# A change to a kernel

A Trainium2 kernel in raw Bass. Each change is traced through the code before it is run; then its result is given, and at the end why.

## The inputs

From the reference program:

~~~python
kernel_name = 'mk_audio_tower_d2_tok_audfeat1024_r4_2c8c79'
~~~

The reference program's inputs, by name, type and shape:

~~~text
x: float32 [16, 256, 256]
L0_attn_Wq: float32 [16, 16, 256]
L0_attn_bq: float32 [16, 16]
L0_attn_Wk: float32 [16, 16, 256]
L0_attn_bk: float32 [16, 16]
L0_attn_Wv: float32 [16, 16, 256]
L0_attn_bv: float32 [16, 16]
L0_ffn_gate_w: bfloat16 [32, 256]
L0_ffn_bias: float32 [32]
L0_ffn_W1: bfloat16 [32, 256, 128]
L0_ffn_W3: bfloat16 [32, 256, 128]
L0_ffn_W2: bfloat16 [32, 128, 256]
L0_ffn_sw1: bfloat16 [128, 256]
L0_ffn_sw3: bfloat16 [128, 256]
L0_ffn_sw2: bfloat16 [256, 128]
L1_attn_Qw: float32 [256, 256]
L1_attn_Kw: float32 [256, 256]
L1_attn_Vw: float32 [256, 256]
L1_ffn_router_w: float32 [8, 256]
L1_ffn_w1: float32 [8, 256, 1024]
L1_ffn_w2: float32 [8, 1024, 256]
~~~

## The kernel

This version passes the check below. Parts that the changes do not touch are left out, as marked.

~~~python
from contextlib import ExitStack, nullcontext
import concourse.bass as bass
from concourse import mybir
ALU = mybir.AluOpType
ACT = mybir.ActivationFunctionType
AX = mybir.AxisListType
F32 = mybir.dt.float32
F32R = mybir.dt.float32r
BF16 = mybir.dt.bfloat16
U32 = mybir.dt.uint32
I32 = mybir.dt.int32
P = 128
# ... lines 13 to 16 left out
HEADS, HEAD = 16, 16
GROUPS = 4
# ... lines 19 to 30 left out
        self.nc, self.made, self.half = nc, {}, ""
# ... lines 32 to 38 left out
        self.made, self.half = {}, "_2"
# ... lines 40 to 43 left out
        self.par = const % 2
    def lap(self):
        return self.const // 2 if self.loop is None else self.loop + self.const // 2
    def made(self, eng, sem, per=1, n=None):
        eng.wait_ge(sem, self.t * per + (per if n is None else n))
    def before(self, eng, sem, back, per=1, n=None):
        if self.const >= back:
            eng.wait_ge(sem, (self.t - back) * per + (per if n is None else n))
        else:
            assert self.loop is None
# ... lines 54 to 59 left out
    def at(loop, const):
        def tile_at(lag):
            c = const - lag
            if loop is None and not 0 <= c < tiles:
                return None
            return Tile(loop, c)
        return tile_at
# ... lines 67 to 73 left out
def settle(eng, sem):
    eng.sem_inc(sem, 1)
# ... lines 76 to 88 left out
        self.S = Sems(nc)
    def sb(self, name, shape, dt, ctx=None):
        return (ctx or self.ctx).enter_context(self.nc.sbuf_tensor(name, shape, dt))
def allocate(k):
    nc, sb = k.nc, k.sb
    k.psum = k.ctx.enter_context(nc.psum_tensor("psum", [P, 8, 512], F32))
    k.bank = [k.psum[:, i] for i in range(8)]
# ... lines 96 to 99 left out
    k.before = sb("before", [P, P], BF16)
# ... lines 101 to 110 left out
    k.stats = sb("stats", [P, 2, 6], F32)
    k.agg = sb("agg", [P, 2, 2], F32)
# ... lines 113 to 124 left out
    k.count0 = sb("count0", [P, 2, E0], BF16)
    k.count1 = sb("count1", [P, E1], BF16)
    k.first_ctx = ExitStack()
    k.zhi, k.zlo = (sb(n, [P, KD, TOKENS], F32R, k.first_ctx) for n in ("zhi", "zlo"))
    k.table0 = nc.dram_tensor("table0", (E0 * CAP0 + P, 2), U32).ap()
    k.table1 = nc.dram_tensor("table1", (E1 * STRIDE1 + P, 2), U32).ap()
    k.z0 = nc.dram_tensor("z0", (TOKENS + PAD0, D), F32).ap()
    k.z1 = nc.dram_tensor("z1", (TOKENS + PAD, D), F32).ap()
    k.acc = nc.dram_tensor("acc", (TOKENS + PAD0, D), F32).ap()
def setup(k):
    nc, S, io = k.nc, k.S, k.io
    n0, n1 = (E0 * CAP0 + P) // P, (E1 * STRIDE1 + P) // P
    with nullcontext(k.tiles) as ctx:
        rows0 = k.sb("rows0", [P, n0], I32, ctx)
        rows1 = k.sb("rows1", [P, n1], I32, ctx)
        low0 = k.sb("low0", [P, n0], I32, ctx)
        low1 = k.sb("low1", [P, n1], I32, ctx)
        init0 = k.sb("init0", [P, n0, 2], U32, ctx)
        init1 = k.sb("init1", [P, n1, 2], U32, ctx)
        rowi = k.sb("rowi", [P, 1], I32, ctx)
        block = k.block
        @block.sync
        def _(sp):
            sp.wait_ge(S("init_made"), 2 + QV)
            sp.dma_start(k.table0.rearrange("(p c) w -> p (c w)", p=P),
                         init0[:].rearrange("p c w -> p (c w)")).then_inc(S("tables_set"), 16)
            sp.dma_start(k.table1.rearrange("(p c) w -> p (c w)", p=P),
                         init1[:].rearrange("p c w -> p (c w)")).then_inc(S("tables_set"), 16)
        @block.gpsimd
        def _(pool):
            pool.memset(k.ident[:], 0.0).then_inc(S("filled"), 1)
            pool.memset(k.causal[:], 0.0).then_inc(S("filled"), 1)
            pool.memset(k.ones_bf[:], 1.0).then_inc(S("filled"), 1)
            pool.memset(k.zeros[:], 0.0)
            pool.memset(k.nhalf[:], -0.5)
            pool.memset(k.eps[:, 0:1], 0.0)
            pool.memset(k.eps[:, 1:2], EPS)
            pool.wait_ge(S("filled"), 3)
            pool.affine_select(out=k.ident[:], in_=k.ident[:], compare_op=ALU.not_equal, fill=1.0, base=0,
                               pattern=[[-1, P]], channel_multiplier=1).then_inc(S("ident_made"), 1)
            pool.affine_select(out=k.causal[:], in_=k.causal[:], compare_op=ALU.is_ge, fill=MASKED, base=0,
                               pattern=[[-1, P]], channel_multiplier=1)
            pool.affine_select(out=k.before[:], in_=k.ones_bf[:], compare_op=ALU.is_gt, fill=0.0, base=0,
                               pattern=[[1, P]], channel_multiplier=-1)
            pool.iota(k.ids[:], pattern=[[P, TILES]], base=0, channel_multiplier=1)
            pool.iota(rowi[:], pattern=[[0, 1]], base=0, channel_multiplier=1).then_inc(S("iotas"), 1)
            pool.iota(rows0[:], pattern=[[1, n0]], base=0, channel_multiplier=n0).then_inc(S("iotas"), 1)
            pool.iota(rows1[:], pattern=[[1, n1]], base=0, channel_multiplier=n1).then_inc(S("iotas"), 1)
            for out, base, step, mult in ((k.iota_e, 0, 1, 0), (k.pidx, 0, 0, 1), (k.trash0, E0 * CAP0, 0, 1),
                                          (k.trash1, E1 * STRIDE1, 0, 1)):
                pool.iota(out[:], pattern=[[step, out.shape[1]]], base=base, channel_multiplier=mult,
                          allow_small_or_imprecise_dtypes=True)
            done(pool, S("setup_done"))
        @block.vector
        def _(dve):
            dve.wait_ge(S("iotas"), 3)
            dve.memset(init0[:].bitcast(F32), 0.0).then_inc(S("init_zero"), 1)
            dve.memset(init1[:].bitcast(F32), 0.0).then_inc(S("init_zero"), 1)
            dve.tensor_scalar(low0[:], rows0[:], PAD0 - 1, None, ALU.bitwise_and).then_inc(S("low_made"), 1)
            dve.tensor_scalar(low1[:], rows1[:], PAD - 1, None, ALU.bitwise_and).then_inc(S("low_made"), 1)
            dve.tensor_scalar(k.of_head_i[:], rowi[:], HEAD.bit_length() - 1, QV - 1, ALU.logical_shift_right,
                              ALU.bitwise_and).then_inc(S("low_made"), 1)
            dve.wait_ge(S("init_zero"), 2)
            dve.wait_ge(S("low_made"), 3)
            dve.tensor_scalar(init0[:, :, 0], low0[:], float(TOKENS), None, ALU.add).then_inc(S("init_made"), 1)
            dve.tensor_scalar(init1[:, :, 0], low1[:], float(TOKENS), None, ALU.add).then_inc(S("init_made"), 1)
            for o in range(QV):
                dve.tensor_scalar(k.of_head[:, o:o + 1], k.of_head_i[:], float(o), None, ALU.is_equal
                                  ).then_inc(S("init_made"), 1)
            dve.wait_ge(S("ident_made"), 1)
            dve.tensor_copy(k.ident_bf[:], k.ident[:])
            done(dve, S("setup_done"))
def token_attention(k):
    nc, S = k.nc, k.S
    with nullcontext(k.tiles) as ctx:
        sb = lambda n, s, d: k.sb("ta_" + n, s, d, ctx)
        bank = k.bank
        xin, xT = sb("xin", [P, 2, D], F32), sb("xT", [P, 2, KD, P], F32)
        mx, shift = sb("mx", [P, 2], F32), sb("shift", [P, 2], F32)
        probs, total, recip = sb("probs", [P, 2, P], F32), sb("total", [P, 2], F32), sb("recip", [P, 2], F32)
# ... lines 205 to 211 stand in the diff
                if t := at(0):
                    t.before(sp, S("ta_xT_turned"), 2)
                    sp.dma_start(xin[:, t.par], k.io["x"][t.t, ::2, :]).then_inc(S(f"ta_xin{t.par}"), 16)
                    sp.dma_start(k.h[:, t.t, :], k.io["x"][t.t, ::2, :]).then_inc(S(f"ta_xin{t.par}"), 16)
            steps(sp, body, TILES, DEPTH, FIRST)
            sp.wait_ge(S("tables_set"), 32)
        @block.tensor
        def _(pe):
            pe.wait_ge(S("setup_done"), 2)
            warm(pe, k, bank[6], 16)
            def body(at):
                if t := at(0):
                    pe.wait_ge(S(f"ta_xin{t.par}"), t.lap() * 32 + 32)
                    t.before(pe, S("ta_xT"), 2)
                    for c in range(KD):
                        mm = pe.transpose(bank[t.par][:, c * P:(c + 1) * P], xin[:, t.par, c * P:(c + 1) * P], k.ident[:])
                    mm.then_inc(S("ta_xT_turned"), 1)
                if t := at(1):
                    t.made(pe, S("ta_xT"))
                    t.before(pe, S("ta_probs"), 2)
                    for c in range(KD):
                        mm = pe.matmul(bank[2 + t.par][:, 0:P], xT[:, t.par, c], xT[:, t.par, c], start=c == 0, stop=c == KD - 1)
                    mm.then_inc(S("ta_scores"), 1)
                if t := at(2):
                    t.made(pe, S("ta_probs"))
                    t.before(pe, S("ta_pT"), 2)
                    pe.transpose(bank[4 + t.par][:, 0:P], probs[:, t.par], k.ident[:]).then_inc(S("ta_pT_turned"), 1)
                if t := at(3):
                    t.made(pe, S("ta_pT"))
                    t.before(pe, S("ta_h"), 2)
                    pe.matmul(bank[6 + t.par][:, 0:D], pT[:, t.par], k.h[:, t.t, :], start=True, stop=True).then_inc(S("ta_out"), 1)
            steps(pe, body, TILES, DEPTH, FIRST)
        @block.scalar
        def _(act):
            act.wait_ge(S("setup_done"), 2)
            act.dma_start(k.wqkv[:], k.io["wqkv"]).then_inc(S("weights_loaded"), 16)
            act.dma_start(k.bqk[:], k.io["bqk"]).then_inc(S("weights_loaded"), 16)
            act.dma_start(k.bv[:], k.io["bv"].partition_broadcast(P)).then_inc(S("weights_loaded"), 16)
            act.dma_start(k.gate_bf[:], k.io["gate"]).then_inc(S("weights_loaded"), 16)
            act.dma_start(k.bias[:], k.io["bias"].partition_broadcast(P)).then_inc(S("weights_loaded"), 16)
            act.dma_start(k.router[:], k.io["router"]).then_inc(S("weights_loaded"), 16)
            act.dma_start(k.wqkv1[:], k.io["wqkv1"]).then_inc(S("weights_loaded"), 16)
            act.dma_start(k.shared_bf[:], k.io["shared"]).then_inc(S("weights_loaded"), 16)
            act.preload_act_table(ACT.Exp)
            def body(at):
                if t := at(0):
                    t.made(act, S("ta_xT_turned"))
                    t.before(act, S("ta_scores"), 2)
                    act.copy(xT[:, t.par].rearrange("p c q -> p (c q)"), bank[t.par][:, 0:D]).then_inc(S("ta_xT"), 1)
                if t := at(1):
                    t.made(act, S("ta_shift"))
                    t.before(act, S("ta_pT_turned"), 2)
                    act.activation(probs[:, t.par], bank[2 + t.par][:, 0:P], ACT.Exp, bias=shift[:, t.par:t.par + 1],
                                   scale=scale, accum_out=total[:, t.par:t.par + 1]).then_inc(S("ta_probs"), 1)
            steps(act, body, TILES, DEPTH, FIRST)
        @block.vector
        def _(dve):
            dve.wait_ge(S("setup_done"), 2)
            def body(at):
                if t := at(1):
# ... lines 272 to 302 stand in the diff
            dve.wait_ge(S("weights_loaded"), 128)
            dve.tensor_copy(k.gate[:], k.gate_bf[:])
            dve.tensor_copy(k.shared[:], k.shared_bf[:])
        @block.gpsimd
        def _(pool):
            pool.wait_ge(S("setup_done"), 2)
            with pool.Fori(0, TILES) as t:
                pool.wait_ge(S("ta_ve"), t + 1)
                pool.tensor_tensor(k.rstd[:, bass.ds(t, 1)], k.mv[:, t, 1:2], k.nhalf[:], ALU.pow)
def head_attention(k):
    nc, S = k.nc, k.S
    with nullcontext(k.tiles) as ctx:
        sb = lambda n, s, d: k.sb("ha_" + n, s, d, ctx)
        bank = k.bank
        z, zT = sb("z", [P, 2, D], F32), sb("zT", [P, 2, KD, P], F32)
        q = [sb(f"q{o}", [P, 2, 2, P], F32) for o in range(QV)]
        kT = sb("kT", [P, 2, 2, P], F32)
        v = sb("v", [P, 2, HEADS, HEAD + 1], F32)
        bqm = sb("bqm", [P, QV, 2], F32)
        mx, shift = sb("mx", [P, 2, HEADS], F32), sb("shift", [P, 2, HEADS], F32)
        probs = sb("probs", [P, 2, HEADS * P], F32)
        pT = sb("pT", [P, GROUPS, 4 * P], F32)
        recip, o = sb("recip", [P, 2, HEADS, 1], F32), sb("o", [P, 2, D], F32)
        z2, z2T = sb("z2", [P, 2, D], F32), sb("z2T", [P, 2, KD, P], F32)
        eg, s1 = sb("eg", [P, 2, E0], F32), sb("s1", [P, 2, E0], F32)
        gate, biased = sb("gate", [P, 2, E0], F32), sb("biased", [P, 2, E0], F32)
        top, topi = sb("top", [P, 2, 8], F32), sb("topi", [P, 2, 8], U32)
        choice = sb("choice", [P, 2, K0], F32)
        onehot, picked = sb("onehot", [P, 2, K0, E0], F32), sb("picked", [P, 2, K0, E0], F32)
        ranked = sb("ranked", [P, 2, K0, E0], F32)
        chosen = sb("chosen", [P, 2, E0], BF16)
        w, wsum, wr = sb("w", [P, 2, K0], F32), sb("wsum", [P, 2, 2], F32), sb("wr", [P, 2, 1], F32)
        rank, kept = sb("rank", [P, 2, K0], F32), sb("kept", [P, 2, K0], F32)
        slot, slot2 = sb("slot", [P, 2, K0], F32), sb("slot2", [P, 2, K0], F32)
        to = sb("to", [P, 2, K0], U32)
        pay = sb("pay", [P, 2, K0, 2], U32)
        B_ZT, B_Q, B_S, B_PT, B_O, B_K = 0, 1, 2, 4, 6, 7
        DEPTH, FIRST = 5, 8
        scale = HEAD ** -0.5
        wq, wk, wv = (k.wqkv[:, n] for n in range(3))
        block = k.block
        @block.tensor
        def _(pe):
            join(pe, S("ta_done"), 4)
            def scores(t, g):
                b = bank[B_S + g % 2]
                if g >= 2:
                    t.made(pe, S("ha_probs"), 4, g - 1)
                else:
                    t.before(pe, S("ha_probs"), 1, 4, g + 3)
                if g == 0:
                    t.made(pe, S("ha_q"), QV)
                    t.made(pe, S("ha_k"), 2)
                rows = slice(g // 2 * QROWS, (g // 2 + 1) * QROWS)
                for n in range(4):
                    mm = pe.matmul(b[:, n * P:(n + 1) * P], q[2 * (g % 2) + n % 2][rows, t.par, n // 2], kT[rows, t.par, n // 2],
                                   start=n == 0, stop=False, skip_group_check=True)
                    yield
                mm = pe.matmul(b[:].rearrange("p (n q) -> p n q", n=4), k.ident_bf[:], bc(k.causal[:].unsqueeze(1), [P, 4, P]),
                               start=False, stop=True, skip_group_check=True)
                mm.then_inc(S("ha_scores"), 1)
                yield
            def turn_probs(t, g):
                t.made(pe, S("ha_probs"), 4, g + 1)
                if g >= 2:
                    t.made(pe, S("ha_pT"), 4, g - 1)
                else:
                    t.before(pe, S("ha_pT"), 1, 4, g + 3)
                for n in range(4):
                    c = (4 * g + n) * P
                    mm = pe.transpose(bank[B_PT + g % 2][:, n * P:(n + 1) * P], probs[:, t.par, c:c + P], k.ident[:])
                mm.then_inc(S("ha_pT_turned"), 1)
            def weigh(t, g):
                t.made(pe, S("ha_pT"), 4, g + 1)
                if g == 0:
                    t.made(pe, S("ha_v"))
                    t.before(pe, S("ha_o"), 1)
                for n in range(4):
                    head = 8 * (n // 2) + 2 * g + n % 2
                    mm = pe.matmul(bank[B_O][:, head * (HEAD + 1):(head + 1) * (HEAD + 1)], pT[:, g, n * P:(n + 1) * P],
# ... lines 383 to 466 left out
            steps(pe, body, TILES, DEPTH, FIRST)
        @block.scalar
        def _(act):
            join(act, S("ta_done"), 4)
            act.preload_act_table(ACT.Exp)
            def copy_probs(t, g):
                t.made(act, S("ha_pT_turned"), 4, g + 1)
                t.before(act, S("ha_out"), 1, 4, g + 1)
                act.copy(pT[:, g], bank[B_PT + g % 2][:]).then_inc(S("ha_pT"), 1)
# ... lines 476 to 526 left out
            steps(act, body, TILES, DEPTH, FIRST)
        @block.vector
        def _(dve):
# ... lines 530 to 547 left out
            def route(r):
# ... lines 549 to 552 left out
                dve.reciprocal(gate[:, r.par], s1[:, r.par]).then_inc(S("r0_gate"), 1)
# ... lines 554 to 558 left out
                settle(dve, S("settled_dve"))
# ... lines 560 to 562 left out
                settle(dve, S("settled_dve"))
# ... lines 564 to 577 left out
            def weights(w_):
# ... lines 579 to 611 left out
                dve.reciprocal(wr[:, par], wsum[:, par, 1:2]).then_inc(S("r0_wr"), 1)
# ... lines 613 to 618 left out
            def norm(p):
# ... lines 620 to 622 left out
                dve.reciprocal(recip[:, par], view[:, :, HEAD:HEAD + 1]).then_inc(S("ha_recip"), 1)
                yield
                p.made(dve, S("ha_recip"))
                dve.tensor_tensor(o[:, par].rearrange("p (h e) -> p h e", h=HEADS), view[:, :, 0:HEAD],
                                  bc(recip[:, par], [P, HEADS, HEAD]), ALU.mult).then_inc(S("ha_o"), 1)
# ... lines 628 to 633 left out
                settle(dve, S("settled_dve"))
                dve.bn_stats(k.stats[:, par], k.h[:, p.t, :]).then_inc(S("ha_stats"), 1)
                yield
                p.made(dve, S("ha_stats"))
                settle(dve, S("settled_dve"))
                dve.bn_aggr(k.agg[:, par], k.stats[:, par]).then_inc(S("ha_mv"), 1)
                yield
                p.made(dve, S("ha_mv"))
                dve.tensor_tensor(k.mv[:, p.t, :], k.agg[:, par], k.eps[:], ALU.add).then_inc(S("ha_ve"), 1)
# ... lines 643 to 698 left out
            steps(dve, body, TILES, DEPTH, FIRST)
        @block.gpsimd
        def _(pool):
            join(pool, S("ta_done"), 4)
            pool.wait_ge(S("tables_set"), 32)
            def body(at):
# ... lines 705 to 712 left out
                if c_:
                    c_.made(pool, S("r0_to"))
                    c_.made(pool, S("r0_pay"), 2)
                    settle(pool, S("settled_pool"))
# ... lines 717 to 720 left out
            steps(pool, body, TILES, DEPTH, FIRST)
# ... lines 722 to 724 left out
        def _(sp):
# ... lines 726 to 733 left out
            steps(sp, body, TILES, DEPTH, FIRST)
# ... lines 735 to 737 left out
def first_mixture(k):
    nc, S = k.nc, k.S
# ... lines 740 to 742 left out
    with nullcontext(k.tiles) as ctx:
        sb = lambda n, s, d: k.sb("m0_" + n, s, d, ctx)
        bank = k.bank
# ... lines 746 to 768 left out
        def _(sp):
# ... lines 770 to 790 left out
            with sp.Fori(0, count) as i:
                for pair in range(TURN // 2):
                    both = [(i * TURN + v, v % 2, v) for v in (2 * pair, 2 * pair + 1)]
                    for m, u, v in both:
                        sp.wait_ge(S("m0_x_turned"), m + 1)
                        settle(sp, S("settled_sp"))
                        rows(expert(bass.ds(m + TURN, 1)), v)
                    for m, u, v in both:
                        sp.wait_ge(S("m0_added"), (m + 1) * 16 * SC)
                        settle(sp, S("settled_sp"))
                        table(expert(bass.ds(m + 2, 1)), (v + 2) % TURN)
                    for m, u, v in both:
                        sp.wait_ge(S("m0_cast"), m + 3)
                        settle(sp, S("settled_sp"))
                        weights(expert(bass.ds(m + TURN, 1)), u)
            for u in range(2):
                sp.wait_ge(S(f"m0_raw{u}"), (count * 2 + 2) * 16)
                settle(sp, S("settled_sp"))
            for v in range(TURN):
                sp.wait_ge(S(f"m0_source{v}"), (count + 1) * 16)
                settle(sp, S("settled_sp"))
                sp.wait_ge(S(f"m0_slots{v}"), (count + (v < 2)) * 16)
                settle(sp, S("settled_sp"))
        @block.gpsimd
        def _(pool):
# ... lines 816 to 829 left out
            with pool.Fori(0, count) as i:
                for v in range(TURN):
                    m, ahead = i * TURN + v, (v + AHEAD) % TURN
                    pool.wait_ge(S(f"m0_source{ahead}"), (i + (v + AHEAD) // TURN) * 16 + 16)
                    settle(pool, S("settled_pool"))
# ... lines 835 to 838 left out
                    settle(pool, S("settled_pool"))
# ... lines 840 to 1005 left out
def last_attention(k):
    nc, S = k.nc, k.S
    with nullcontext(k.tiles) as ctx:
        sb = lambda n, s, d: k.sb("la_" + n, s, d, ctx)
        bank = k.bank
# ... lines 1011 to 1014 left out
        probs, total, recip = sb("probs", [P, 2, P], F32), sb("total", [P, 2], F32), sb("recip", [P, 2], F32)
        pT = sb("pT", [P, 2, P], F32)
# ... lines 1017 to 1030 left out
        DEPTH, FIRST = 6, 8
# ... lines 1032 to 1036 left out
        def _(sp):
# ... lines 1038 to 1049 left out
            steps(sp, body, TILES, DEPTH, FIRST)
# ... lines 1051 to 1054 left out
        def _(pe):
            def body(at):
# ... lines 1057 to 1082 left out
                if p:
# ... lines 1084 to 1086 left out
                    pe.matmul(bank[B_O][:, 0:D], pT[:, p.par], v[:, p.par], start=True, stop=True).then_inc(S("la_o"), 1)
# ... lines 1088 to 1115 left out
            steps(pe, body, TILES, DEPTH, FIRST)
        @block.scalar
        def _(act):
            act.preload_act_table(ACT.Exp)
            def body(at):
                f, s, p, r, cc = at(1), at(2), at(3), at(4), pair(at(5))
                if p:
                    p.made(act, S("la_pT_turned"))
                    p.before(act, S("la_o"), 2)
                    act.copy(pT[:, p.par], bank[B_PT][:, 0:P]).then_inc(S("la_pT"), 1)
# ... lines 1126 to 1129 left out
                if s:
                    s.made(act, S("la_shift"))
                    s.before(act, S("la_pT_turned"), 2)
                    act.activation(probs[:, s.par], bank[B_S][:, 0:P], ACT.Exp, bias=shift[:, s.par:s.par + 1], scale=scale,
                                   accum_out=total[:, s.par:s.par + 1]).then_inc(S("la_probs"), 1)
# ... lines 1135 to 1150 left out
            steps(act, body, TILES, DEPTH, FIRST)
        @block.vector
        def _(dve):
            dve.memset(k.count1[:], 0.0).then_inc(S("la_set"), 1)
            dve.wait_ge(S("la_set"), 1)
            def norm(t, tag, stats, agg):
                t.made(dve, S(f"la_{tag}"))
                settle(dve, S("settled_dve"))
                dve.bn_stats(stats[:, t.par], k.h[:, t.t, :]).then_inc(S(f"la_{tag}_stats"), 1)
                yield
                t.made(dve, S(f"la_{tag}_stats"))
                settle(dve, S("settled_dve"))
                dve.bn_aggr(agg[:, t.par], stats[:, t.par]).then_inc(S(f"la_{tag}_mv"), 1)
                yield
                t.made(dve, S(f"la_{tag}_mv"))
                dve.tensor_tensor(k.mv[:, t.t, :], agg[:, t.par], k.eps[:], ALU.add
                                  ).then_inc(S(f"la_{tag}_ve"), 1)
                yield
            def route(rr):
# ... lines 1170 to 1181 left out
                dve.reciprocal(erecip[:], esum[:]).then_inc(S("r1_erecip"), 1)
# ... lines 1183 to 1187 left out
                for t in range(2):
                    settle(dve, S("settled_dve"))
                    dve.max(top[:, t], prob[:, t]).then_inc(S("r1_top"), 1)
                    yield
                for t in range(2):
                    rr.made(dve, S("r1_top"), 2, t + 1)
                    settle(dve, S("settled_dve"))
# ... lines 1195 to 1211 left out
            def weights(ww):
# ... lines 1213 to 1225 left out
                dve.reciprocal(wr[:], wsum[:]).then_inc(S("r1_wr"), 1)
# ... lines 1227 to 1261 left out
            def weighed(p):
                p.made(dve, S("la_probs"))
                dve.reciprocal(recip[:, p.par:p.par + 1], total[:, p.par:p.par + 1]).then_inc(S("la_recip"), 1)
# ... lines 1265 to 1267 left out
                dve.scalar_tensor_tensor(k.h[:, p.t, :], bank[B_O][:, 0:D], recip[:, p.par:p.par + 1], k.h[:, p.t, :],
                                         ALU.mult, ALU.add).then_inc(S("la_h"), 1)
                yield
                yield from norm(p, "h", k.stats, k.agg)
# ... lines 1272 to 1301 left out
            steps(dve, body, TILES, DEPTH, FIRST)
        @block.gpsimd
        def _(pool):
            def body(at):
# ... lines 1306 to 1316 left out
                for pr, t in ((ww, 0), (w2, 1)):
                    if pr:
                        pr.made(pool, S("r1_to"))
                        pr.made(pool, S("r1_pay"), 2)
                        settle(pool, S("settled_pool"))
# ... lines 1322 to 1325 left out
            steps(pool, body, TILES, DEPTH + 1, FIRST)
            pool.wait_ge(S("r1_scattered"), 16 * K1 * TILES)
def second_mixture(k):
    nc, S = k.nc, k.S
# ... lines 1330 to 1336 left out
    with nullcontext(k.tiles) as ctx:
        sb = lambda n, s, d: k.sb("m1_" + n, s, d, ctx)
        bank = k.bank
# ... lines 1340 to 1355 left out
        DEPTH, FIRST = 1, 2
# ... lines 1357 to 1363 left out
        def _(sp):
# ... lines 1365 to 1376 left out
            steps(sp, body, E1, DEPTH, FIRST)
        @block.gpsimd
        def _(pool):
            def body(at):
                x_, c_ = at(0), at(1)
                if x_:
                    pool.wait_ge(S(f"m1_slots{x_.par}"), x_.lap() * 16 + 16)
                    x_.before(pool, S("m1_x_turned"), 2, ROUNDS)
                    settle(pool, S("settled_pool"))
# ... lines 1386 to 1390 left out
                if c_:
                    for c in range(SC):
# ... lines 1393 to 1396 left out
                        settle(pool, S("settled_pool"))
# ... lines 1398 to 1400 left out
            steps(pool, body, E1, DEPTH, FIRST)
            pool.wait_ge(S("m1_added"), E1 * ALL)
        @block.tensor
        def _(pe):
# ... lines 1405 to 1464 left out
            steps(pe, body, E1, DEPTH, FIRST)
        @block.scalar
        def _(act):
# ... lines 1468 to 1498 left out
            steps(act, body, E1, DEPTH, FIRST)
        @block.vector
        def _(dve):
# ... lines 1502 to 1546 left out
            steps(dve, body, E1, DEPTH, FIRST)
# ... lines 1548 to 1599 left out
~~~

## The check

Each version is built for the chip and then run in the instruction-level simulator with its race detector on. The run must end, and the outputs must be finite and agree with the reference within bounds. A version can fail by a data race, a semaphore race, a deadlock, NaN or inf, wrong values, a read of memory that it has not written, or a refusal by the build. The simulator fills memory that was never written with NaN and refuses most reads of bytes that still belong to an earlier tile. The race detector takes semaphore waits and drains, with what follows from them, as order. Queue order serves between TensorE's matmuls and transposes, except in the row-tile case below; on another engine it does not order a compute instruction's write after an earlier compute instruction's read, whatever the distance. It also counts as data races, when nothing orders them, two engines on one PSUM bank and 32-partition quadrant, reads included; two matmuls from different row tiles of one tiling mode into one bank and quadrant; and two Pool instructions in which different Q7 cores both read or both write the same 16 partitions, the cores being counted from each operand's start partition. A wait on an engine's compute instruction covers its earlier compute instructions. Most reads of SBUF or PSUM bytes last written under another tensor's name are refused, padding included.

## Change 1, to the kernel above

~~~diff
--- before.py
+++ after.py
@@ -205,7 +205,7 @@
         pT = sb("pT", [P, 2, P], F32)
         scale = D ** -0.5
         block = k.block
-        DEPTH, FIRST = 3, 6
+        DEPTH, FIRST = 4, 6
         @block.sync
         def _(sp):
             def body(at):
@@ -272,31 +272,33 @@
                     t.made(dve, S("ta_scores"))
                     t.before(dve, S("ta_shift"), 2)
                     dve.tensor_reduce(mx[:, t.par:t.par + 1], bank[2 + t.par][:, 0:P], AX.X, ALU.max).then_inc(S("ta_max"), 1)
-                if t := at(3):
-                    t.made(dve, S("ta_probs"))
-                    t.before(dve, S("ta_h"), 2)
-                    dve.reciprocal(recip[:, t.par:t.par + 1], total[:, t.par:t.par + 1]).then_inc(S("ta_recip"), 1)
+                if t := at(4):
+                    t.made(dve, S("ta_h"))
+                    settle(dve, S("settled_dve"))
+                    dve.bn_stats(k.stats[:, t.par], k.h[:, t.t, :]).then_inc(S("ta_stats"), 1)
                 if t := at(1):
                     t.made(dve, S("ta_max"))
                     t.before(dve, S("ta_probs"), 2)
                     dve.tensor_scalar(shift[:, t.par:t.par + 1], mx[:, t.par:t.par + 1], -scale, None,
                                       ALU.mult).then_inc(S("ta_shift"), 1)
                 if t := at(3):
+                    t.made(dve, S("ta_probs"))
+                    t.before(dve, S("ta_h"), 2)
+                    dve.reciprocal(recip[:, t.par:t.par + 1], total[:, t.par:t.par + 1]).then_inc(S("ta_recip"), 1)
+                if t := at(2):
+                    t.made(dve, S("ta_pT_turned"))
+                    t.before(dve, S("ta_out"), 2)
+                    dve.tensor_copy(pT[:, t.par], bank[4 + t.par][:, 0:P]).then_inc(S("ta_pT"), 1)
+                if t := at(4):
+                    t.made(dve, S("ta_stats"))
+                    settle(dve, S("settled_dve"))
+                    dve.bn_aggr(k.agg[:, t.par], k.stats[:, t.par]).then_inc(S("ta_mv"), 1)
+                if t := at(3):
                     t.made(dve, S("ta_recip"))
                     t.made(dve, S("ta_out"))
                     dve.tensor_scalar(k.h[:, t.t, :], bank[6 + t.par][:, 0:D], recip[:, t.par:t.par + 1], None,
                                       ALU.mult).then_inc(S("ta_h"), 1)
-                if t := at(2):
-                    t.made(dve, S("ta_pT_turned"))
-                    t.before(dve, S("ta_out"), 2)
-                    dve.tensor_copy(pT[:, t.par], bank[4 + t.par][:, 0:P]).then_inc(S("ta_pT"), 1)
-                if t := at(3):
-                    t.made(dve, S("ta_h"))
-                    settle(dve, S("settled_dve"))
-                    dve.bn_stats(k.stats[:, t.par], k.h[:, t.t, :]).then_inc(S("ta_stats"), 1)
-                    t.made(dve, S("ta_stats"))
-                    settle(dve, S("settled_dve"))
-                    dve.bn_aggr(k.agg[:, t.par], k.stats[:, t.par]).then_inc(S("ta_mv"), 1)
+                if t := at(4):
                     t.made(dve, S("ta_mv"))
                     dve.tensor_tensor(k.mv[:, t.t, :], k.agg[:, t.par], k.eps[:], ALU.add).then_inc(S("ta_ve"), 1)
             steps(dve, body, TILES, DEPTH, FIRST)
~~~

### Trace

1. Diff hunks in order.
- `DEPTH, FIRST = 3, 6` becomes `4, 6`, which every token-attention `steps` call receives.
- bn_stats moves to `at(4)`, ahead of shift. It touches `k.stats[par]`, `k.h` and `ta_stats`.
- reciprocal stays at lag 3 but moves from before shift to after it. It touches `total[par]`, `recip[par]` and `ta_recip`.
- The pT copy (lag 2) moves above the h scaling. It touches banks 4/5, `pT` and `ta_pT`.
- bn_aggr and the eps add go to `at(4)`. They touch `k.agg`, `k.mv`, `ta_mv` and `ta_ve`.
- The h scaling stays at lag 3, between aggr and the eps add.

2. Does lag 4 break `before`'s assertion, or lose tiles? The body of `steps` is left out. With FIRST = 6, a first looped trip at 6 would give lag 4 const 2, and no lag-4 block calls `before`. Lag 3 gives const 3, which meets `const >= back` for back 2. `DEPTH` is 4, so the drain is told of the extra lag. Nothing printed fails here.

3. Is there a wait cycle? At DVE step i the order is max(i-1), stats(i-4), shift(i-1), recip(i-3), pT(i-2), aggr(i-4), h(i-3), ve(i-4).
- PE step i runs turn x(i), scores(i-1), turn probs(i-2), out(i-3). out(i-3) needs pT(i-3) from DVE step i-1 and h(i-5) from step i-2.
- The pT copy of i-2 needs turn probs(i-2), which needs probs(i-2) from ACT step i-1, which needs shift(i-2) from DVE step i-1.
- At i=4 this reads stats(0), shift(3), recip(1), pT(2), aggr(0), h(1), ve(0). `ta_h` for tile 0 came in step 3. Every dependency points backwards, so no cycle appears.

4. Are the normalisation buffers safe at lag 4?
- stats(t) reads `k.h` after `t.made(dve, S("ta_h"))`, and aggr(t) waits on `ta_stats`.
- stats(t) overwrites what aggr(t-2) read. The eps add of t-2 waited on `ta_mv` two steps earlier, which closes it.
- aggr(t) overwrites `k.agg[par]`, read by the eps add of t-2 in step t+2. The `ta_h` count for tile t comes from h(t) in step t+3, issued later, so waiting for it covers that add.

5. Is the pT move safe? pT(t) waits for `ta_out` of t-2 before overwriting `pT[par]`, and for `ta_pT_turned` before reading the bank. PE reuses banks 4/5 only after `ta_pT` of t-2. Banks 6/7 are rewritten only after `ta_h` of t-2. These hold in the new order.

6. Who protects `total[par]`? Its writer is ACT: `accum_out=total[:, t.par:t.par + 1]`, at lag 1. Its reader is DVE's `dve.reciprocal(recip..., total...)`, at lag 3. ACT's waits before writing are `t.made(act, S("ta_shift"))` and `t.before(act, S("ta_pT_turned"), 2)`. Neither names `ta_recip`.
- Before the change, DVE step 3 ran max(2), recip(0), shift(2). ACT's wait for `ta_shift` >= 3 therefore covered recip(0).
- After it, step 3 runs max(2), shift(2), recip(0). The count reaches 3 before recip(0) has even been issued.

7. Does another chain order recip(0) before activation(2)? ACT step 3 also waits for `ta_pT_turned` >= 1. PE's turn of probs(0) waits on `ta_probs` only, the DVE recip playing no part. The xT copy of tile 3 waits on `ta_xT_turned` >= 4 and `ta_scores` >= 2. Those lead to the xin DMA, `ta_xT` and `ta_probs` of earlier tiles, again not to recip(0). `ta_recip` is awaited only by DVE. `ta_h` of 0, which does cover recip, is awaited by PE for out(2), itself after activation(2). No path exists.

8. In a middle trip, tiles 4 and 6 share parity 0. DVE step 7 signals shift(6), then issues recip(4), while ACT step 7 may write `total[0]` for tile 6. The last tile t races recip(t-2) in the same way. The Trainium skill's overview ("Trainium Architecture — The Big Picture") says engines run in parallel and synchronise only through semaphores, so this write-after-read is open. A late recip would take tile t's sum, a finite wrong scale, but the unordered pair comes first.

9. Weighing: steps 2 to 5 leave no printed fault. Steps 6 and 7 leave ACT's `total` write and DVE's `total` read unordered from tile 2 on, whatever the timing. The expected first failure is a data race on the SBUF tensor `ta_total`.

Verdict before the run: it fails with a data race (chance of passing: 4 in 100).

### Result

The version failed with a data race.

~~~text
RaceCondition: Single-core race (core 0)
WRITE(ta_total) without proper synchronization with prior op READ(ta_total) which is DVE instruction #20, but this WRITE is only synchronized with DVE instructions through #19.
Prior Instruction I-417 : DVE Reciprocal wait:S[ta_probs]>=1 out=[dt.float32@ta_recip_set:[[2, 128], [1, 1]]] in=[dt.float32@ta_total_set:[[2, 128], [1, 1]]]  update:S[ta_recip]++1
Current Instruction I-350 : ACT Activation wait:S[ta_pT_turned]>=1 out=[dt.float32@ta_probs_set:[[256, 128], [1, 128]], dt.float32@ta_total_set:[[2, 128], [1, 1]]] in=[dt.float32@psum_set+1024:[[4096, 128], [1, 128]], dt.float32@ta_shift_set:[[2, 128], [1, 1]], 0.0625, 0] func=ActivationFunctionType.Exp  update:S[ta_probs]++1
~~~

## Trying a fix

Steps 6 and 7 found it: the READ, I-417, DVE #20, is recip(0); the WRITE, I-350, is ACT's activation(2), synchronised only through DVE #19. ACT must wait for `ta_recip` of t-2; this keeps the new DVE order.

~~~diff
--- before.py
+++ after.py
@@ -262,4 +262,5 @@
                     t.made(act, S("ta_shift"))
                     t.before(act, S("ta_pT_turned"), 2)
+                    t.before(act, S("ta_recip"), 2)
                     act.activation(probs[:, t.par], bank[2 + t.par][:, 0:P], ACT.Exp, bias=shift[:, t.par:t.par + 1],
                                    scale=scale, accum_out=total[:, t.par:t.par + 1]).then_inc(S("ta_probs"), 1)
~~~

Activation(t) now follows recip(t-2), the last reader of its `total` column. That recip needs probs(t-2) and earlier DVE work, never activation(t), so no wait cycle arises. DVE waits for each `ta_recip` before the next reciprocal, so the increment that ACT did not count is ordered after the counted ones. What remains is a second fault in the lag-4 normalisation or the left-out `steps`; the buffers recount cleanly. Chance of passing: 90 in 100.

The patched version passed the check.

The pass confirms that the added wait orders ACT's write after the reciprocal's read in this check; the patched version was not run on a chip. The patch cures the fault and keeps every line of the change. It gives up only the freedom of activation(t) to start before recip(t-2) is done, which the two-slot `total` cannot allow. By the code, the reciprocal's old place before shift would order it too, at the cost of that part of the move.

## Why change 1 failed

The rule comes from the check's statement: a wait on an engine's compute instruction covers its earlier compute instructions, not later ones. Before the change the reciprocal stood above the `ta_shift` increment, so ACT's existing wait on shift also covered the read of `total`, though it did not name it.

A chip is exposed as well: the Trainium skill's "Trainium Architecture — The Big Picture" says engines run in parallel and synchronise only through semaphores. A late reciprocal could use the later tile's sum; no run shows how often.

The trace in hindsight. The forecast before the failing run was right. Step 6 decided it by comparing the two DVE orders around `ta_shift`, and step 7 closed the other routes; the message agrees with both. Step 2 rested on the left-out body of `steps`, as it said. The patched version keeps depth 4, the lag-4 normalisation, the earlier pT copy and the reciprocal's new place, so its pass settles the doubts of steps 2 to 5 for this check. The last-trip claim in step 8 and the wrong scale are not run.

To carry over. When a software-pipelined block is moved past another on the same engine, list which other engines touch the buffers it reads or writes. For each conflicting access that must come later, check that some wait, or a chain of waits, still covers the moved instruction; an increment that used to come after it may now come before it.
